# A change to a kernel

A Trainium2 kernel in raw Bass. Each change is traced through the code before it is run; then its result is given, and at the end why.

## The inputs

The reference program's inputs, by name, type and shape:

~~~text
x: float32 [4, 256, 256]
ctx_2048: float32 [4, 64, 256]
itok_BxS_0_1023: int32 [4, 256]
L0_xattn_ln_w: float32 [256]
L0_xattn_ln_b: float32 [256]
L0_xattn_wq: float32 [2048, 256]
L0_xattn_wq_scale: float32 []
L0_xattn_q_in_scale: float32 [256]
L0_xattn_wqx: float32 [2048, 256]
L0_xattn_wqx_scale: float32 []
L0_xattn_qx_in_scale: float32 [256]
L0_xattn_wk: float32 [1024, 256]
L0_xattn_wk_scale: float32 []
L0_xattn_k_in_scale: float32 [256]
L0_xattn_wv: float32 [1024, 256]
L0_xattn_wv_scale: float32 []
L0_xattn_v_in_scale: float32 [256]
L0_xattn_w_kv_x: float32 [2048, 256]
L0_xattn_qln_w: float32 [128]
L0_xattn_qln_b: float32 [128]
L0_xattn_kln_w: float32 [128]
L0_xattn_kln_b: float32 [128]
L0_xattn_qxln_w: float32 [128]
L0_xattn_qxln_b: float32 [128]
L0_xattn_kxln_w: float32 [128]
L0_xattn_kxln_b: float32 [128]
L0_xattn_wproj: float32 [256, 4096]
L0_xattn_proj_w_scale: float32 []
L0_xattn_proj_in_scale: float32 []
L0_xattn_proj_smooth: float32 [4096]
L0_ffn_gate_weight: float32 [32, 256]
L0_ffn_gate_up_proj: float32 [32, 192, 256]
L0_ffn_down_proj: float32 [32, 256, 96]
L0_ffn_similarity: float32 [32, 32]
L1_xattn_W_kvc: float32 [256, 64]
L1_xattn_W_dq: float32 [256, 96]
L1_xattn_W_uq: float32 [96, 2048]
L1_xattn_W_qr: float32 [96, 1024]
L1_xattn_W_uk: float32 [64, 2048]
L1_xattn_W_kr: float32 [64, 64]
L1_xattn_W_uv: float32 [64, 2048]
L1_xattn_W_o: float32 [2048, 256]
L1_ffn_wq_gate: int32 [704, 256]
L1_ffn_s_gate: float32 [704]
L1_ffn_wq_up: int32 [704, 256]
L1_ffn_s_up: float32 [704]
L1_ffn_wq_down: int32 [256, 704]
L1_ffn_s_down: float32 [256]
~~~

## The kernel

This version passes the check below. Parts that the changes do not touch are left out, as marked.

~~~python
from contextlib import ExitStack
import concourse.bass as bass
from concourse import mybir
import numpy as np
ALU = mybir.AluOpType
ACT = mybir.ActivationFunctionType
F32 = mybir.dt.float32
FR = mybir.dt.float32r
BF = mybir.dt.bfloat16
U16 = mybir.dt.uint16
U32 = mybir.dt.uint32
I32 = mybir.dt.int32
X = mybir.AxisListType.X
PE, AC, DV, PO, SP = "pe", "ac", "dv", "po", "sp"
EPS = 1e-5
NEG = 1e30
class Queues:
    LIMIT = 3000
    def __init__(self, nc, ctx):
        self.nc, self.ctx = nc, ctx
        self.q = {e: [] for e in (PE, AC, DV, PO, SP)}
# ... lines 22 to 25 left out
    def do(self, e, fns, waits=()):
        if e not in self.sem or self.n[e] >= self.LIMIT:
            self.sem[e], self.n[e] = self.fresh(f"s_{e}_"), 0
        self.n[e] += 1
        self.q[e].append(("run", tuple(w for w in waits if w), fns if isinstance(fns, list) else [fns], self.sem[e], 1))
        return (self.sem[e], self.n[e])
# ... lines 32 to 38 left out
    def play(self, e, eng):
        seen = {}
        for kind, waits, what, s, inc in self.q[e]:
            for ws, wv in waits:
                if seen.get(ws.name, 0) < wv:
                    eng.wait_ge(ws, wv)
                    seen[ws.name] = wv
            if kind == "run":
                for f in what:
                    ins = f(eng)
                ins.then_inc(s, inc)
            elif kind == "dma":
                eng.dma_start(what[0], what[1]).then_inc(s, inc)
class Ring:
    def __init__(self, n, base=0, users=None):
        self.n, self.at, self.base = n, 0, base
        self.users = [list(u) for u in users] if users else [[] for _ in range(n)]
    def take(self):
        i = self.at % self.n
        self.at += 1
        w, self.users[i] = self.users[i], []
        return i + self.base, w
    def free(self, i, *tokens):
        self.users[i - self.base] += tokens
def program(nc, A, out, stages=4):
    ctx = ExitStack()
    Q = Queues(nc, ctx)
    do = Q.do
    def bcast(ap, shape):
        return ap.to_broadcast(shape) if hasattr(ap, "to_broadcast") else ap.broadcast_to(shape)
    with ctx:
# ... lines 70 to 76 stand in the diff
        st = sb("st", [128, 8, 6], F32)
        mv = sb("mv", [128, 8, 2], F32)
        rs = sb("rs", [128, 8], F32)
        xn = sb("xn", [128, 8, 256], F32)
        xin = A["x"].rearrange("(c p) d -> p c d", p=128)
        t_x = [Q.dma(SP, [(xt[:, 4 * h:4 * h + 4, :], xin[:, 4 * h:4 * h + 4, :])]) for h in range(2)]
        t_id = Q.dma(AC, [(idf[:], A["idf"])])
        t_ctx = Q.dma(AC, [(ctxT[:], A["ctxT"].rearrange("(k p) t -> p k t", p=128))])
        NWS = 3
        NWS = 3
        wst = [sb(f"wst{i}", [128, 2, 256], F32) for i in range(NWS)]
        wring = Ring(NWS)
        state = {}
        ve = sb("ve", [128, 8], F32)
        nt = sb("nt", [128, 8], F32)
        dring = Ring(2)
        def newton(y, v, n, t):
            t = do(DV, lambda e: e.tensor_tensor(n, y, y, ALU.mult), [t])
            t = do(DV, lambda e: e.tensor_tensor(n, n, v, ALU.mult), [t])
            t = do(DV, lambda e: e.tensor_scalar(n, n, -0.5, 1.5, ALU.mult, ALU.add), [t])
            return do(DV, lambda e: e.tensor_tensor(y, y, n, ALU.mult), [t])
        def layernorm(src, ready, dst, chunks=range(8)):
            c0_, c1_ = chunks[0], chunks[-1] + 1
            for c in chunks:
                t = do(DV, lambda e, c=c: e.bn_stats(st[:, c, :], src[:, c, :]), ready)
            for c in chunks:
                t_mv = do(DV, lambda e, c=c: e.bn_aggr(mv[:, c, :], st[:, c, :]), [t])
            t = do(DV, lambda e: e.tensor_scalar(ve[:, c0_:c1_], mv[:, c0_:c1_, 1], EPS, None, ALU.add), [t_mv])
# ... lines 105 to 109 left out
        def rsqrt(v, y, n, ready, eng):
            t = do(DV, lambda e: e.tensor_scalar(v, v, EPS, None, ALU.add), ready)
            t = do(DV, lambda e: e.tensor_scalar(y.bitcast(I32), v.bitcast(I32), 1, None, ALU.logical_shift_right), [t])
            t = do(DV, lambda e: e.tensor_scalar(y.bitcast(I32), y.bitcast(I32), -1.0, float(0x5F3759DF), ALU.mult, ALU.add), [t])
            for _ in range(3):
                t = do(eng, lambda e: e.tensor_tensor(n, y, y, ALU.mult), [t])
                t = do(eng, lambda e: e.tensor_tensor(n, n, v, ALU.mult), [t])
                t = do(eng, lambda e: e.tensor_scalar(n, n, -0.5, 1.5, ALU.mult, ALU.add), [t])
                t = do(eng, lambda e: e.tensor_tensor(y, y, n, ALU.mult), [t])
            return t
        def split(src, hi, lo, ready, users, eh=AC, el=DV):
            if eh == AC:
                th = do(AC, lambda e: e.activation(hi, src, ACT.Copy), [*ready, *users])
            else:
                th = do(eh, lambda e: e.tensor_copy(hi, src), [*ready, *users])
            tl = do(el, lambda e: e.tensor_tensor(lo, src, hi.bitcast(F32), ALU.subtract), [*ready, th, *users])
            return [th, tl]
        def ln_batch(bb, ready, n=1):
            cs, b2 = range(2 * bb, 2 * bb + 2 * n), slice(2 * bb, 2 * bb + 2 * n)
            for c in cs:
                t = do(DV, lambda e, c=c: e.bn_stats(st[:, c, :], xt[:, c, :]), ready)
# ... lines 131 to 133 left out
            for c in cs:
                t_ = do(DV, lambda e, c=c: e.tensor_scalar(xn[:, c, :], xt[:, c, :], mv[:, c, 0:1], rs[:, c:c + 1],
                                                           ALU.subtract, ALU.mult), [t])
            return t_
        def turn_batch(bb, t_n, evac):
            b, w = banks.take()
            t = do(PE, [lambda e, b=b, k=k, ci=ci: e.transpose(
# ... lines 141 to 145 left out
        def turn(src, t_src, evac, halves=(0, 1)):
            for h in halves:
                for k in range(2):
                    b, w = banks.take()
                    t = do(PE, [lambda e, b=b, c=c, k=k: e.transpose(PS[:, b, (c % 4) * 128:(c % 4 + 1) * 128],
# ... lines 151 to 170 left out
        def keys():
            td1 = Q.dma(SP, [(wdq[:], A["wdq"]), (wkvc[:], A["wkvc"]), (wkr[:], A["wkr"]), (tb_[:], A["rope"])])
# ... lines 173 to 177 left out
            t = do(PE, [lambda e, b=b, k=k: e.matmul(PS[0:64, b, 0:256], wkvc[:, k, :], ctxT[:, k, :],
# ... lines 179 to 182 left out
            t = do(PE, [lambda e, b=b, bb=bb, k=k, o=o: e.matmul(
# ... lines 184 to 190 left out
            t = do(PE, [lambda e, b=b, z=z: e.matmul(PS[:, b, z * 256:(z + 1) * 256], wkr[:, z, :], KA[0:64, :],
# ... lines 192 to 198 left out
            t = do(PO, lambda e: e.tensor_tensor(K2[:], kt[:, 0, :], kt[:, 1, :], ALU.add), [t])
# ... lines 200 to 205 left out
            td2 = Q.dma(SP, [(wuq[:], A["wuq"]), (wuk[:], A["wuk"]), (aw[:, :, 64:128], A["wqr"]), (wrt[:], A["wrt"])])
            yield
            tk["aw"] = [td2]
            for z in range(2):
                b, w = banks.take()
                t = do(PE, [lambda e, b=b, h=h: e.matmul(PS[0:96, b, h % 8 * 64:h % 8 * 64 + 64], wuq[:, h, :], wuk[:, h, :],
# ... lines 212 to 217 left out
        with c0:
# ... lines 219 to 222 left out
            t_vec = Q.dma(AC, [(vec[:], A["vec"]), (ln8[:], A["ln8"]), (smo[:], A["smo"]), (sca[:], A["sca"])])
            ivec = sb("ivec", [128, 4, 2], F32, c0)
            ismo = sb("ismo", [128, 32], F32, c0)
            sproj = sb("sproj", [128, 1], F32, c0)
            t_iv = do(DV, lambda e: e.reciprocal(ivec[:].rearrange("p a b -> p (a b)"), vec[:, 4:12]), [t_vec])
            t_is = do(DV, lambda e: e.reciprocal(ismo[:, :], smo[:, :]), [t_vec])
            t_sp = do(DV, lambda e: e.tensor_tensor(sproj[:], sca[:, 4:5], sca[:, 5:6], ALU.mult), [t_vec])
# ... lines 230 to 239 left out
            PH = sb("PH", [128, 8, 256], FR, c0)
            PL = sb("PL", [128, 8, 256], FR, c0)
            cat = sb("cat", [128, 8, 256], FR, c0)
# ... lines 243 to 248 left out
            t_h0 = []
            for h in range(2):
                t_h = layernorm(xt, [t_x[h]], xn, range(4 * h, 4 * h + 4))
                t_h0.append(t_h[-1])
                t_hn = layernorm(xn, [t_h[-1]], xn, range(4 * h, 4 * h + 4))
                turn(xn, [None] * (4 * h) + t_hn, ev_ln, (h,))
            def quant(y, tmpF, tmpT, dst, t_y, free):
                t = do(DV, lambda e: e.tensor_scalar(y, y, 448.0, -448.0, ALU.min, ALU.max), [*t_y])
                t = do(DV, lambda e: e.tensor_scalar(tmpF.bitcast(U16), y.bitcast(U16), 0x7F80, 0x0040,
                                                     ALU.bitwise_and, ALU.bitwise_or), [t, *free])
                t = do(DV, lambda e: e.tensor_scalar(tmpF, tmpF, 1.5 * 2.0 ** -6, None, ALU.max), [t])
                t = do(DV, lambda e: e.scalar_tensor_tensor(tmpT, tmpF, float(2 ** 20), y, ALU.mult, ALU.add), [t])
                return do(DV, lambda e: e.scalar_tensor_tensor(dst, tmpF, -float(2 ** 20), tmpT, ALU.mult, ALU.add), [t])
            t_xq = {}
            t_q = {}
            QORDER = [(h, i) for h in range(2) for i in (2, 3, 0, 1)]
            def div(n):
                h, i = QORDER[n]
                for k in range(2):
                    t_q[n] = do(AC, lambda e, k=k: e.activation(
                        tbs[:, n % 2, k, :], lnT[:, k, h * 512:(h + 1) * 512], ACT.Copy, scale=ivec[:, i, k:k + 1]),
                        [t_iv, *t_ln[h], t_xq.get(n - 2)])
            def quantise(n):
                h, i = QORDER[n]
                ts = []
                for k in range(2):
                    x_, q_, s_ = lnT[:, k, h * 512:(h + 1) * 512], tbs[:, n % 2, k, :], vec[:, 4 + 2 * i + k:5 + 2 * i + k]
                    t = do(DV, lambda e, k=k, x_=x_, q_=q_, s_=s_: e.scalar_tensor_tensor(
                        rb[:, k, :], q_, s_, x_, ALU.mult, ALU.subtract), [t_q[n], t_xq.get(n - 1)])
                    ts.append(do(DV, lambda e, k=k, q_=q_: e.scalar_tensor_tensor(
                        yb[:, k, :], rb[:, k, :], nivec[:, i, k:k + 1], q_, ALU.mult, ALU.add), [t, t_niv]))
                t_xq[n] = t_xq[h, i] = quant(yb[:], fb[:], tbs[:, n % 2, :, :], xq[i][:, :, h * 512:(h + 1) * 512], ts, [])
# ... lines 281 to 287 stand in the diff
                if scale is not None:
                    for k in range(2):
                        ts = do(PO, lambda e, i=i, k=k: e.tensor_scalar(
                            wst[i][:, k, :], wst[i][:, k, :], scale[:, k:k + 1], 1.0, ALU.mult, ALU.mult), [t, t_vec])
                    t = ts
                if eh == AC:
                    th = do(AC, lambda e, i=i: e.activation(hi, wst[i][:], ACT.Copy), [t, *users])
                else:
                    th = do(PO, lambda e, i=i: e.tensor_scalar(hi, wst[i][:], 1.0, 1.0, ALU.mult, ALU.mult), [t, *users])
                tl = do(el, lambda e, i=i: e.tensor_tensor(lo, wst[i][:], hi.bitcast(F32), ALU.subtract), [th, *users])
                wring.free(i, tl)
                return tl
            def load_w(gp, js=range(6)):
                toks = state.setdefault(("w", gp), {})
                for j in js:
# ... lines 303 to 312 stand in the diff
            NP_ = 5
            P = [sb(f"P{i}", [128, 2, 256], F32, c0) for i in range(NP_)]
            raw = sb("raw", [128, 4, 1280], F32, c0)
            raws = Ring(4)
            vr = sb("vr", [128, 8, 256], F32, c0)
            vrs = Ring(8)
            kraw = sb("kraw", [128, 2, 256], F32, c0)
            vx = sb("vx", [64, 4, 256], F32, c0)
            st6 = sb("st6", [128, 24, 6], F32, c0)
            mvq = sb("mvq", [128, 2, 20, 2], F32, c0)
            rsq = sb("rsq", [128, 2, 20], F32, c0)
            ntq = sb("ntq", [128, 20], F32, c0)
            mvk = sb("mvk", [128, 4, 2], F32, c0)
            rsk = sb("rsk", [128, 4], F32, c0)
            kxT = sb("kxT", [128, 2, 256], F32, c0)
            sm = [sb(f"sm{i}", [128, 3, 8], F32, c0) for i in range(NP_)]
            smr = Ring(NP_)
            NPT = 4
            PT = [sb(f"PT{i}", [128, 2, 256], F32, c0) for i in range(NPT)]
            ptr = Ring(NPT)
            yT = sb("yT", [128, 8, 256], BF, c0)
            yt = yb[:].rearrange("p a b -> p (a b)").bitcast(F32)
            yF = fb[:, 0, :]
            slot, vslot, t_st = {}, {}, {}
            SEG = [[(0, 0, 512, 0)], [(1, 512, 512, 0)], [(2, 1024, 256, 0), (3, 1280, 256, 256)]]
            def P1(gp, c, j):
                if (gp, c) not in slot:
# ... lines 340 to 347 left out
                for s, w0, n, o in SEG[j]:
                    for k in range(2):
                        for i, W in enumerate((WH, WL)):
                            fns.append(lambda e, s=s, k=k, W=W, w0=w0, n=n, o=o, b=b, i=i: e.matmul(
                                PS[:, b, o:o + n], xq[s][:, k, tc], W[:, k, w0:w0 + n],
                                start=(k == 0 and i == 0), stop=(k == 1 and i == 1)))
                t = do(PE, fns, [*w, *[t_xq[c // 4, s] for s, _, _, _ in SEG[j]], tw[2 * j], tw[2 * j + 1]])
# ... lines 355 to 364 left out
            def ST(gp, c, j):
# ... lines 366 to 369 left out
                for h in hs:
                    ts = do(DV, lambda e, h=h: e.bn_stats(st6[:, o + h, :], raw[:, r, h * 128:(h + 1) * 128]),
                            [state["ev", gp, c, j], state.get(("st", o, j))])
                for h in hs:
                    ta = do(DV, lambda e, h=h: e.bn_aggr(mvq[:, par, o + h, :], st6[:, o + h, :]),
                            [ts, state.get(("nm", gp * 4 + c // 2 - 2))])
                state["st", o, j] = ta
                t_st[gp, c, j] = ta
            def NM(s):
# ... lines 379 to 383 left out
                for h in (8, 9, 0, 1, 2, 3, 4, 5, 6, 7):
                    for ci in range(2):
                        v = raw[:, slot[gp, 2 * bb + ci], h * 128:(h + 1) * 128]
                        tn = do(PO, lambda e, v=v, ci=ci, h=h: e.tensor_scalar(
                            v, v, mvq[:, par, ci * 10 + h, 0:1], rsq[:, par, ci * 10 + h:ci * 10 + h + 1],
                            ALU.add, ALU.mult), [t])
                        state["nmh", s, ci, h] = tn
                state["nm", s] = tn
            def KX(gp):
                i, w = wring.take()
                td = Q.dma(SP, [(wst[i][:], A["wkvx"][gp, :, :, 0:256])], w)
                b, w = banks.take()
                t = do(PE, [lambda e, c=c, k=k, b=b: e.matmul(
# ... lines 397 to 399 left out
                state["kx", gp] = do(AC, lambda e, b=b: e.activation(kraw[:].rearrange("p a b -> p (a b)"), PS[:, b, :], ACT.Copy),
                                     [t, *state.get("kraw", [])])
                banks.free(b, state["kx", gp])
            def KS(gp):
                for i in range(4):
                    ts = do(DV, lambda e, i=i: e.bn_stats(st6[:, 20 + i, :], kraw[:, i // 2, (i % 2) * 128:(i % 2 + 1) * 128]),
                            [state["kx", gp], state.get("st2")])
                for i in range(4):
                    ta = do(DV, lambda e, i=i: e.bn_aggr(mvk[:, i, :], st6[:, 20 + i, :]), [ts, state.get("kn")])
# ... lines 409 to 411 left out
                for i in range(4):
                    v = kraw[:, i // 2, (i % 2) * 128:(i % 2 + 1) * 128]
                    t2 = do(PO, lambda e, v=v, i=i: e.tensor_scalar(v, v, mvk[:, i, 0:1], rsk[:, i:i + 1],
                                                                   ALU.add, ALU.mult), [t])
                state["kn"] = t2
            def KT(gp):
                b, w = banks.take()
                tp = do(PE, [lambda e, b=b, i=i: e.transpose(
# ... lines 420 to 422 left out
                te = do(AC, lambda e, b=b: e.activation(kxT[:].rearrange("p a b -> p (a b)"), PS[:, b, :], ACT.Identity,
                                                        scale=ln8[:, 6:7], bias=ln8[:, 7:8]),
                        [tp, *state.get(("kxu", gp - 1), [])])
                banks.free(b, te)
                state["kxT", gp] = te
            def VX(gp):
                i, w = wring.take()
                td = Q.dma(SP, [(wst[i][:], A["wkvx"][gp, :, :, 256:512])], w)
                tv = []
                for j in range(2):
                    b, w = banks.take()
                    t = do(PE, [lambda e, q=q, k=k, b=b: e.matmul(
                        PS[0:64, b, (q % 2) * 256:(q % 2 + 1) * 256], ctxT[:, k, q * 64:(q + 1) * 64], wst[i][:, k, :],
                        start=(k == 0), stop=(k == 1)) for q in (2 * j, 2 * j + 1) for k in range(2)], [*w, td])
                    tv.append(do(AC, lambda e, b=b, j=j: e.activation(
                        vx[:, 2 * j:2 * j + 2, :].rearrange("p a b -> p (a b)"), PS[0:64, b, :], ACT.Copy),
                        [t, *state.get(("vxu", gp - 1), [])]))
# ... lines 440 to 442 left out
            def P2(s, j):
# ... lines 444 to 451 left out
                tp = do(PE, fns, [*w, *[state["nmh", s, ci, 2 * j + 1] for ci in range(2)], t_id])
# ... lines 453 to 455 left out
                te = do(AC, lambda e, b=b: e.activation(
                    dst[:, o:o + 2, :].rearrange("p a b -> p (a b)"), PS[:, b, :], ACT.Identity,
                    scale=ln8[:, v:v + 1], bias=ln8[:, v + 1:v + 2]), [tp, *t_l8, *state.get(("qu", s - 2), [])])
# ... lines 459 to 464 left out
            def scores(u):
# ... lines 466 to 470 left out
                t = do(PE, [lambda e, b=b, c=c: e.matmul(
# ... lines 472 to 475 left out
                for c in range(2):
                    tx = do(AC, lambda e, b=b, c=c: e.activation(
                        P[i][:, c, :], PS[:, b, c * 256:(c + 1) * 256], ACT.Exp,
                        bias=sm[i][:, 0, c:c + 1], accum_out=sm[i][:, 1, c:c + 1]), [tm, *w])
                banks.free(b, tx)
                state.setdefault(("qu", s), []).append(t)
                return i, tx
            def norm(u, st_):
                i, tx = st_
                tr = do(DV, lambda e: e.reciprocal(sm[i][:, 2, 0:2], sm[i][:, 1, 0:2]), [tx])
# ... lines 486 to 489 left out
            def turn_p(u, st_):
# ... lines 491 to 494 left out
                t = do(PE, [lambda e, b=b, c=c, tc=tc: e.transpose(
# ... lines 496 to 505 left out
            def times_v(u, st_):
# ... lines 507 to 511 left out
                t = do(PE, [lambda e, b=b, tc=tc: e.matmul(
# ... lines 513 to 517 left out
                ty = do(AC, lambda e, b=b: e.activation(
                    yT[:, h, :], PS[:, b, 0:256], ACT.Copy, scale=ismo[:, k:k + 1]), [t, t_is, state.get(("q8", s - 1, h // 2))])
                banks.free(b, ty)
                state["yt", s, h] = ty
# ... lines 522 to 524 left out
            def x_scores(u):
# ... lines 526 to 530 left out
                t = do(PE, [lambda e, b=b, h=h, c=c: e.matmul(
# ... lines 532 to 534 left out
                state.setdefault(("qu", s), []).append(t)
                state.setdefault(("kxu", gp), []).append(t)
# ... lines 537 to 544 left out
            def x_norm(u, st_):
                i, tx = st_
                p3 = P[i][:].rearrange("p a b -> p (a b)").rearrange("p (j t) -> p j t", t=64)
                tm = do(DV, lambda e: e.tensor_reduce(sm[i][:, 1, :], p3, X, ALU.add), [tx])
# ... lines 549 to 551 left out
            def x_turn(u, st_):
                i, tn = st_
                zs = []
                for g in range(2):
                    z, zw = ptr.take()
                    b, bw = banks.take()
                    t = do(PE, [lambda e, b=b, j=j, g=g: e.transpose(
                        PS[0:64, b, j * 128:(j + 1) * 128],
                        P[i][:].rearrange("p a b -> p (a b)")[:, (4 * g + j) * 64:(4 * g + j + 1) * 64],
                        idf[:, :]) for j in range(4)], [*bw, tn])
                    dst = PT[z][0:64].rearrange("p a b -> p (a b)")
                    if 4 + g in PTDV:
                        te = do(DV, lambda e, b=b, dst=dst: e.tensor_copy(dst, PS[0:64, b, :]), [t, *zw])
                    else:
                        te = do(AC, lambda e, b=b, dst=dst: e.activation(dst, PS[0:64, b, :], ACT.Copy), [t, *zw])
                    zs.append((z, te))
                    banks.free(b, te)
                smr.free(i, t)
                return zs
            def x_times_v(u, zs):
                s, _ = u
                gp, bb = s // 4, s % 4
                for g, (z, te) in enumerate(zs):
                    b, bw = banks.take()
                    t = do(PE, lambda e, b=b, g=g, z=z: e.matmul(
                        PS[:, b, :], vx[:, bb, g * 128:(g + 1) * 128], PT[z][0:64].rearrange("p a b -> p (a b)"),
                        start=True, stop=True), [*bw, te, *state["vx", gp]])
                    ptr.free(z, t)
                    for h in range(2):
                        k = 8 * gp + 4 + 2 * g + h
                        ty = do(AC, lambda e, b=b, h=h, k=k, g=g: e.activation(
                            yT[:, 4 + 2 * g + h, :], PS[:, b, h * 256:(h + 1) * 256], ACT.Copy, scale=ismo[:, k:k + 1]),
                            [t, t_is, state.get(("q8", s - 1, 2 + g))])
                        state["yt", s, 4 + 2 * g + h] = ty
                    banks.free(b, ty)
                state.setdefault(("vxu", gp), []).append(t)
# ... lines 588 to 610 stand in the diff
            VX(0)
            load_w(0, (4, 5, 0, 1, 2, 3))
            div(0)
            div(1)
            KS(0)
            quantise(0)
            quantise(1)
            for n, j in enumerate(PARTS):
                for c in range(4):
                    P1(0, c, j)
                if n < 2:
                    quantise(2 + n)
                for c in (0, 1) if n == 2 else range(4):
                    ST(0, c, j)
            KT(0)
            NM(0)
            for c in (2, 3):
                ST(0, c, PARTS[2])
            NM(1)
            quantise(4)
            quantise(5)
            for j in P2ORDER:
                P2(0, j)
            xv = xq[0], xq[1]
            def x_split(b, t):
                bb = state["xs"]
                cols = slice(bb * 256, (bb + 1) * 256)
                ps = PS[:, b, :].rearrange("p (k t) -> p k t", k=2)
                return split(ps, xv[0][:, :, cols], xv[1][:, :, cols], [t], state["lastP1"])
            def moe_load(j, el):
                i = j % 6
                v = lambda W: W[:].rearrange("p a b -> p (a b)")[:, i * 512:(i + 1) * 512].rearrange("p (a b) -> p a b", a=2)
                state["gu", j] = pieces(A["wgu"][j].rearrange("p g k m -> p g (k m)"), v(WH), v(WL),
                                        state["lastP1"] if j < 6 else state["guu", j - 6], None, AC, el)
            def dn_load(j):
# ... lines 646 to 648 left out
                users = state["lastP1"] if j < 8 else state["dnu", j - 8]
                t = Q.dma(SP, [(dst_[i][:], A["wdn"][j])], w)
                th = do(PO, lambda e: e.tensor_scalar(hi, dst_[i][:], 1.0, 1.0, ALU.mult, ALU.mult), [t, *users])
# ... lines 652 to 655 left out
            def flow(u):
                for n in range(len(line) - 1, -1, -1):
                    u_, k, st_ = line[n]
                    x = u_[1] == 4
                    if k == 2:
                        (x_times_v if x else times_v)(u_, st_)
                        line.pop(n)
                    elif k == 1:
                        line[n] = (u_, 2, (x_turn if x else turn_p)(u_, st_))
                    else:
                        line[n] = (u_, 1, (x_norm if x else norm)(u_, st_))
                if u:
                    line.insert(0, (u, 0, (x_scores if u[1] == 4 else scores)(u)))
            def filler(s, k):
                gp = s // 4
                if s == 0 and k < 2:
                    quantise(6 + k)
                if s + 2 < STEPS:
                    g2, b2 = (s + 2) // 4, (s + 2) % 4
                    if k < 3:
                        for c in (2 * b2, 2 * b2 + 1):
                            P1(g2, c, PARTS[k])
                        if b2 == 3 and g2 < 3:
                            load_w(g2 + 1, (2 * PARTS[k], 2 * PARTS[k] + 1))
                    if 0 < k < 4:
                        for c in (2 * b2, 2 * b2 + 1):
                            ST(g2, c, PARTS[k - 1])
                    if k == 3:
                        NM(s + 2)
# ... lines 685 to 691 stand in the diff
                    KS(gp + 1)
                if s % 4 == 0 and 0 < s < STEPS:
                    if k == 2:
# ... lines 695 to 713 stand in the diff
                        moe_load(k, PO)
                        dn_load(k)
                    if s == 16 and k == 0:
# ... lines 717 to 724 stand in the diff
                    next(key)
                for k in range(5):
                    flow((s, k))
                    filler(s, k)
            for k in range(5):
                flow(None)
# ... lines 731 to 736 stand in the diff
        def fence(tokens):
            for e in (PE, AC, DV, PO, SP):
                Q.wait(e, tokens)
        def split_turn(t_src, hi, lo, toks):
            def ev(k, h, b, t):
                ts = split(PS[:, b, :], hi[:, k, h * 512:(h + 1) * 512], lo[:, k, h * 512:(h + 1) * 512], [t], [])
                toks.extend(ts)
                return ts[1]
            turn(xn, t_src, ev)
        def gated(c, xh, xl, name, held, nb=3):
            r4, hr = Ring(4, 0, held[:4]), Ring(nb)
            sg, hf = ([sb(f"{name}{n}{i}", [128, 512], F32, c) for i in range(nb)] for n in ("sg", "hf"))
            hh, hl = ([sb(f"{name}{n}{i}", [128, 512], FR, c) for i in range(nb)] for n in ("hh", "hl"))
            begun = set()
            def front(W, h, waits):
                out_ = []
                cols = slice(h * 512, (h + 1) * 512)
                for gu in range(2):
                    b, w = r4.take()
                    ops = [(k, wi, a) for k in range(2) for wi, a in ((0, xh), (0, xl), (1, xh))]
                    fns = [lambda e, b=b, k=k, wi=wi, a=a, n=n, gu=gu: e.matmul(
                        PS[:, b, :], W[wi][:, gu, k, :], a[:, k, cols], start=(n == 0), stop=(n == 5))
                        for n, (k, wi, a) in enumerate(ops)]
                    out_ += [b, do(PE, fns, [*w, *waits])]
                return out_
            def down(h, i, D, waits, last=False):
                first = h not in begun
                begun.add(h)
                fns = []
                for cc in range(4):
                    ch = 4 * h + cc
                    for p, (a, w) in enumerate(((hh, 0), (hh, 1), (hl, 0))):
                        fns.append(lambda e, a=a, w=w, ch=ch, cc=cc, p=p: e.matmul(
                            PS[:, 4 + ch // 2, ch % 2 * 256:ch % 2 * 256 + 256], a[i][:, cc * 128:(cc + 1) * 128],
                            D[w], start=(first and p == 0 and ch % 2 == 0), stop=(last and p == 2),
                            skip_group_check=True))
                t = do(PE, fns, [*waits, *([w for b in (4 + 2 * h, 5 + 2 * h) for w in held[b]] if first else [])])
                hr.free(i, t)
                return t
            return r4, hr, sg, hf, hh, hl, front, down
        end = [state["x", bb][0] for bb in range(4)]
        wuq = sl("wuq", [128, 16, 96])
        wuk = sl("wuk", [128, 16, 64])
        aw = sl("aw", [96, 16, 128])
        wrt = sl("wrt", [96, 1024])
        Bp = sl("Bp", [128, 8, 256])
        c1 = ExitStack()
# ... lines 784 to 790 stand in the diff
                sel = sb("m_sel", [96, 3072], BF, c1)
                gst = sb("m_gst", [128, 64], F32, c1)
                gh = sb("m_gh", [128, 2, 32], FR, c1)
                gl = sb("m_gl", [128, 2, 32], FR, c1)
                bd = sb("m_bd", [128, 128], F32, c1)
                pr = sb("m_pr", [128, 8, 32], F32, c1)
                s8 = sb("m_s8", [128, 8], F32, c1)
                v8 = sb("m_v8", [128, 8, 8], F32, c1)
                i8 = sb("m_i8", [128, 8, 8], U32, c1)
                i8f = sb("m_i8f", [128, 64], F32, c1)
                OH = sb("m_OH", [128, 64, 32], F32, c1)
                OT = sb("m_OT", [128, 8, 128], F32, c1)
                RR = sb("m_RR", [128, 8, 128], F32, c1)
                tmp = [sb(f"m_tmp{i}", [128, 512], F32, c1) for i in range(2)]
                cand = sb("m_cand", [128, 32, 4], F32, c1)
                best = sb("m_best", [128, 32], F32, c1)
                e4 = sb("m_e4", [128, 32, 4], F32, c1)
                fi = sb("m_fi", [128, 32], F32, c1)
                ge = sb("m_ge", [128, 32], F32, c1)
                wa = sb("m_wa", [128, 32], F32, c1)
                co = sb("m_co", [128, 8, 8], F32, c1)
                ac_ = sb("m_ac", [128, 8, 4], F32, c1)
                cw = sb("m_cw", [128, 8, 32], F32, c1)
                c3 = sb("m_c3", [128, 8, 96], BF, c1)
                cwT = sb("m_cwT", [96, 1024], BF, c1)
                t_g = Q.dma(SP, [(gst[:], A["gate"]), (cst[:], A["cst"]), (idb[:], A["idb"]), (sel[:], A["sel"])])
                t_z = do(DV, lambda e: e.memset(bd[:], 0.0))
                t_bd = Q.dma(SP, [(bd[32 * j:32 * j + 32, 32 * j:32 * j + 32], A["sim"]) for j in range(4)], [t_z])
                iota, i48 = cst[:, 0:32], cst[:, 32:36]
                next(key)
                tx = [t for bb in range(4) for t in state["xs", bb]]
                tgs = split(gst[:], gh[:].rearrange("p a b -> p (a b)"), gl[:].rearrange("p a b -> p (a b)"), [t_g], [])
                t = do(DV, lambda e: e.scalar_tensor_tensor(tmp[0][:, 0:128], idf[:, :], -1.0, bd[:], ALU.mult, ALU.mult), [t_bd, t_id])
                t = do(DV, lambda e: e.tensor_tensor(bd[:], bd[:], tmp[0][:, 0:128], ALU.add), [t])
                t_bd = do(DV, lambda e: e.tensor_tensor(bd[:], bd[:], idf[:, :], ALU.add), [t])
                def router():
# ... lines 827 to 836 left out
                    t = do(PE, fns, [*w, *tx, *tgs])
# ... lines 838 to 843 left out
                    t = do(DV, lambda e: e.tensor_reduce(s8[:], pr[:], X, ALU.add), [t])
# ... lines 845 to 853 left out
                    t = do(DV, lambda e: e.tensor_reduce(s8[:], v8[:], X, ALU.add), [tv])
# ... lines 855 to 859 left out
                    for hh_ in range(2):
                        b, w = banks.take()
                        t = do(PE, [lambda e, b=b, c=c: e.transpose(
# ... lines 863 to 869 left out
                    for hh_ in range(2):
                        b, w = banks.take()
                        t = do(PE, [lambda e, b=b, c=c: e.matmul(
# ... lines 873 to 878 left out
                    for c in range(8):
# ... lines 880 to 884 left out
                        tc_[c % 2] = do(DV, lambda e, c=c: e.tensor_reduce(
                            cand[:, c * 4:c * 4 + 4, :].rearrange("p a b -> p (a b)"), tmp[c % 2][:].rearrange("p (q e) -> p q e", e=32), X, ALU.add), [t])
# ... lines 887 to 899 left out
                    t = do(DV, lambda e: e.tensor_reduce(ac_[:], e4[:].rearrange("p (c j) i -> p c i j", j=4), X, ALU.add), [t])
                    t = do(DV, lambda e: e.tensor_tensor(co[:, :, 0:4], v8[:, :, 0:4], ac_[:], ALU.add), [t])
                    t = do(DV, lambda e: e.tensor_tensor(OH[:], OH[:], up(co[:].rearrange("p a b -> p (a b)"), 32), ALU.mult), [t, t2])
                    t = do(DV, lambda e: e.tensor_reduce(cw[:], OH[:].rearrange("p (c r) e -> p c e r", r=8), X, ALU.add), [t])
# ... lines 904 to 911 left out
                    t = do(PE, [lambda e, c=c, pb=pb: e.transpose(pb[:, c * 128:(c + 1) * 128], c3[:, c, :], idb[:, :])
# ... lines 913 to 917 left out
                r4, hr, sg, hf, hh, hl, front, down = gated(c1, xh, xl, "m_", low + [[]] * 4, 2)
# ... lines 919 to 924 left out
                ur = Ring(2)
                t_pre = {}
                def gu_of(j):
                    v = lambda W: W[:].rearrange("p a b -> p (a b)")[:, j % 6 * 512:j % 6 * 512 + 512].rearrange(
# ... lines 929 to 932 left out
                def fronted(j, h):
                    bg, tg, bu, tu = front(gu_of(j), h, [state["gu", j], *[t for bb in (2 * h, 2 * h + 1) for t in state["xs", bb]]])
                    state.setdefault(("guu", j), []).append(tu)
# ... lines 936 to 946 left out
                def weighed(j, h):
# ... lines 948 to 950 left out
                    tcb = do(PE, lambda e: e.matmul(PS[:, b, :], sel[:, j * 128:(j + 1) * 128],
# ... lines 952 to 963 left out
                    if (j, h) == (NPRE, 0):
                        state["wo"] = Q.dma(AC, [(wuv, A["wuv"]), (wo, A["wo"])], [t])
                    return j, h, i, split(hf[i][:], hh[i][:], hl[i][:], [t], hw)
                def multiplied(u, last=False):
                    j, h, i, t_h = u
                    waits = [*t_h, state["dn", j], *([w for us in banks.users for w in us] if j == 0 else [])]
                    t = down(h, i, dn_of(j), waits, last)
                    state.setdefault(("dnu", j), []).append(t)
# ... lines 972 to 987 left out
                def settle(h, t_y):
                    for bb in (2 * h, 2 * h + 1):
                        xv = xt[:, 2 * bb:2 * bb + 2, :].rearrange("p a b -> p (a b)")
                        end[bb] = do(DV, lambda e, bb=bb, xv=xv: e.tensor_tensor(xv, PS[:, 4 + bb, :], xv, ALU.add), [t_y])
                    if stages > 2:
# ... lines 993 to 1006 left out
                for z in range(4):
                    b, w = r4.take()
                    t = do(PE, [lambda e, b=b, p=p, o=o: e.matmul(
# ... lines 1010 to 1016 left out
        with c2:
            if stages > 2:
                banks = Ring(8, 0, [*r4.users, *[[t] for t in end]])
# ... lines 1020 to 1022 left out
                t_fs = Q.dma(SP, [(fsc[:], A["fsc"])])
                cl = ExitStack()
                with cl:
# ... lines 1026 to 1032 left out
                    t_seg = Q.dma(SP, [(seg[:], A["seg"])])
# ... lines 1034 to 1039 left out
                    fh, fl = (W[:].rearrange("p a b -> p (a b)").rearrange("p (j n) -> p j n", j=6) for W in (WH, WL))
# ... lines 1041 to 1043 left out
                    for j in range(9):
                        i, w = wring.take()
                        if j < 6:
                            src, hi, lo = A["fgu"][j], fh[:, j, :], fl[:, j, :]
                        else:
                            q_ = 2 * (j - 6)
                            src, hi, lo = A["fdn"][:, q_ * 256:q_ * 256 + 512], \
# ... lines 1051 to 1054 left out
                        t = do(PO, lambda e, wf=wf: e.tensor_scalar(wf, wf.bitcast(I32), -128.0, 1.0, ALU.add, ALU.mult), [td])
# ... lines 1056 to 1060 left out
                    def compress(bb):
# ... lines 1062 to 1065 left out
                        t = do(PE, [lambda e, b=b, k=k: e.matmul(PS[0:96, b, 0:256], wdq[:, k, :], x2T[:, k, cols],
# ... lines 1067 to 1071 left out
                    def queries(bb, part):
                        i = bb % 2
                        for kind, p in [("A", p) for p in range(8)][4 * part:4 * part + 4] if part < 2 else [("B", p) for p in range(4)]:
                            dst, tab = (QA[i], 0) if kind == "A" else (QB[i], 256)
                            b, w = banks.take()
                            t = do(PE, [lambda e, b=b, hh=hh, p=p, kind=kind: e.matmul(
                                PS[:, b, hh * 256:(hh + 1) * 256],
                                aw[:, 2 * p + hh, :] if kind == "A" else wrt[:, (2 * p + hh) * 128:(2 * p + hh + 1) * 128],
                                qcT[:, bb * 256:(bb + 1) * 256], start=True, stop=True) for hh in range(2)],
                                [*w, t_qc[bb], *tk["aw"]])
                            te = do(DV, lambda e, b=b, p=p, dst=dst, tab=tab: e.tensor_tensor(
                                dst[:, 2 * p:2 * p + 2, :], PS[:, b, :].rearrange("p (a t) -> p a t", a=2),
                                tb_[:, tab:tab + 256].unsqueeze(1).to_broadcast([128, 2, 256]), ALU.mult),
                                [t, tk["tb"], *qu.get(bb - 2, [])])
                            tq.setdefault(bb, []).append(te)
                            banks.free(b, te)
                    def mask():
# ... lines 1089 to 1095 left out
                        tk["mk"] = do(DV, lambda e: e.tensor_scalar(mk[:], mk[:], NEG, -NEG, ALU.mult, ALU.add), [t])
                    def soft(c):
# ... lines 1098 to 1101 left out
                        for z in range(2):
                            b, w = banks.take()
                            fns = []
                            for p in range(4 * z, 4 * z + 4):
                                fns.append(lambda e, b=b, p=p: e.matmul(
                                    PS[:, b, p % 4 * 128:p % 4 * 128 + 128], QB[bb % 2][:, p, cc:cc + 128],
                                    KZ[:, bb, :, :].rearrange("p a t -> p (a t)"), start=True, stop=False, skip_group_check=True))
                                for o in range(2):
                                    fns.append(lambda e, b=b, p=p, o=o: e.matmul(
                                        PS[:, b, p % 4 * 128 + o * 64:p % 4 * 128 + o * 64 + 64], QA[bb % 2][:, 2 * p + o, cc:cc + 128],
                                        KA[:, bb * 64:(bb + 1) * 64], start=False, stop=True, skip_group_check=True))
                            t = do(PE, fns, [*w, *tq[bb], *tk["kz"]])
                            ms.append(do(DV, lambda e, b=b, z=z: e.scalar_tensor_tensor(
                                S_[:, z * 512:(z + 1) * 512].rearrange("p (h t) -> p h t", h=8),
                                PS[:, b, :].rearrange("p (h t) -> p h t", h=8), float(1.0 / np.sqrt(np.float32(192.0))),
                                mk[:, c, :].unsqueeze(1).to_broadcast([128, 8, 64]), ALU.mult, ALU.add),
                                [t, tk["mk"], *su.get(i, [])]))
                            banks.free(b, ms[-1])
                        qu.setdefault(bb, []).append(t)
# ... lines 1121 to 1125 left out
                    def scaled(c):
                        i = c % 2
                        s3 = S[i][:].rearrange("p (h t) -> p h t", h=16)
                        t = do(DV, lambda e: e.tensor_reduce(s16[i][:, 1, :], s3, X, ALU.add), [sx[c]])
# ... lines 1130 to 1132 left out
                    def turned(c):
                        ci = c % 2
                        for z in range(2):
                            b, w = banks.take()
                            t = do(PE, [lambda e, b=b, p=p: e.transpose(
                                PS[:, b, p % 4 * 128:p % 4 * 128 + 128], S[ci][:, p * 128:(p + 1) * 128], idf[:, :])
                                for p in range(4 * z, 4 * z + 4)], [*w, ts_[c]])
                            tp_.setdefault(c // 2, []).append(do(AC, lambda e, b=b, z=z: e.activation(
# ... lines 1141 to 1144 left out
                    def values(bb):
                        for z in range(4):
                            b, w = banks.take()
                            t = do(PE, lambda e, b=b, z=z: e.matmul(
                                PS[:, b, :], BDK[:, bb, :], PT1[:, 2 * z:2 * z + 2, :].rearrange("p a b -> p (a b)"),
                                start=True, stop=True), [*w, *tp_[bb], tk["bk"]])
                            te_.setdefault(bb, []).append(do(AC, lambda e, b=b, z=z: e.activation(
# ... lines 1152 to 1155 left out
                    def project(bb):
                        b, w = banks.take()
                        t = do(PE, [lambda e, b=b, ci=ci, p=p: e.matmul(
# ... lines 1159 to 1161 left out
                        xv = xt[:, 2 * bb:2 * bb + 2, :].rearrange("p a b -> p (a b)")
                        end[bb] = do(DV, lambda e, b=b: e.tensor_tensor(xv, PS[:, b, :], xv, ALU.add), [t, tk["ln", bb]])
                        banks.free(b, end[bb])
                        if stages > 3:
# ... lines 1166 to 1178 left out
                    for bb in range(4):
# ... lines 1180 to 1194 left out
                        if bb and stages > 3:
# ... lines 1196 to 1199 left out
                if stages > 3:
                    for e_ in (AC, DV):
                        Q.wait(e_, t_end)
                    r4, hr, fsg, fhf, fhh, fhl, front, down = gated(c2, xq[0], xq[1], "f_", banks.users)
                    old, banks = banks, Ring(1, 7, [banks.users[7]])
# ... lines 1205 to 1214 left out
                    def f_end(bb, t_y):
                        xv, nv = xt[:, 2 * bb:2 * bb + 2, :], xn[:, 2 * bb:2 * bb + 2, :]
# ... lines 1217 to 1219 left out
                        end[bb] = do(DV, lambda e: e.tensor_tensor(xv, xv, nv, ALU.add), [t])
                    order = [(j, h) for h in range(2) for j in range(3)] + [(j, h) for j in range(3, 6) for h in range(2)]
                    pend = None
                    for n, (j, h) in enumerate(order):
                        if n == 2:
                            f_split(3)
                            old.users[7] = banks.users[0]
# ... lines 1227 to 1237 left out
        t_out = [Q.dma(SP, [(xo[:, 4 * h:4 * h + 4, :], xt[:, 4 * h:4 * h + 4, :])], end[2 * h:2 * h + 2]) for h in range(2)]
# ... lines 1239 to 1250 left out
        def _(e):
            Q.play(PE, e)
# ... lines 1253 to 1255 left out
def layout(v):
# ... lines 1257 to 1263 left out
    two = lambda a: a.reshape(2, 128).T
    o["vec"] = f(np.concatenate([two(g[L + n]) for n in (
# ... lines 1266 to 1276 left out
    wp = g[L + "wproj"].reshape(256, 2, 4, 4, 128)
    o["wproj"] = f(wp.transpose(2, 4, 1, 3, 0).reshape(4, 128, 8, 256))
# ... lines 1279 to 1320 left out
def kernel(**inputs):
# ... lines 1322 to 1325 left out
    A = {n: nc.dram_tensor(f"in_{n}", a.shape, mybir.dt.from_np(a.dtype), kind="ExternalInput").ap()
         for n, a in arrays.items()}
    out = nc.dram_tensor("out_x", (1024, 256), F32, kind="ExternalOutput").ap()
    program(nc, A, out)
    r = run_bass_kernel_spmd(nc, [{f"in_{n}": a for n, a in arrays.items()}], core_ids=[0])
    return r.results[0]["out_x"].reshape(4, 256, 256)
~~~

## The check

Each version is built for the chip and then run in the instruction-level simulator with its race detector on. The run must end, and the outputs must be finite and agree with the reference within bounds. A version can fail by a data race, a semaphore race, a deadlock, NaN or inf, wrong values, a read of memory that it has not written, or a refusal by the build. The simulator fills memory that was never written with NaN and refuses most reads of bytes that still belong to an earlier tile.

## Change 1, to the kernel above

~~~diff
--- before.py
+++ after.py
@@ -70,7 +70,7 @@
         def sb(name, shape, dt, c=ctx):
             return c.enter_context(nc.sbuf_tensor(name, shape, dt))
         PS = ctx.enter_context(nc.psum_tensor("PS", [128, 8, 512], F32))
-        banks = Ring(8)
+        banks, obank = Ring(7), Ring(1, 7)
         xt = sb("xt", [128, 8, 256], F32)
         idf = sb("idf", [128, 128], F32)
         ctxT = sb("ctxT", [128, 2, 256], F32)
@@ -281,7 +281,6 @@
                 if n + 2 < 8:
                     div(n + 2)
             w_users = [[] for _ in range(6)]
-            p_users = []
             def pieces(src, hi, lo, users, scale=None, eh=PO, el=PO):
                 i, w = wring.take()
                 t = Q.dma(SP, [(wst[i][:], src)], w)
@@ -303,10 +302,9 @@
                     s, o = (0, 0, 1, 1, 2, 3)[j], slice(j * 256, (j + 1) * 256)
                     toks[j] = pieces(A["wall"][gp, :, :, o], WH[:, :, o], WL[:, :, o], w_users[j], vec[:, 4 + 2 * s:6 + 2 * s])
                     w_users[j] = []
-            def load_p(gp, js=range(4), eh=AC, el=DV):
-                state.setdefault(("p", gp), []).extend(
-                    pieces(A["wproj"][gp, :, 2 * j:2 * j + 2, :], PH[:, 2 * j:2 * j + 2, :], PL[:, 2 * j:2 * j + 2, :],
-                           list(p_users), None, eh, el) for j in js)
+            def load_p(gp, j, users, eh=AC, el=DV):
+                state.setdefault(("p", gp), {})[j] = pieces(
+                    A["wproj"][gp, :, 2 * j:2 * j + 2, :], PH[:, 2 * j:2 * j + 2, :], PL[:, 2 * j:2 * j + 2, :], users, None, eh, el)
             qT = [sb(f"qT{i}", [128, 4, 256], F32, c0) for i in range(2)]
             qxT = [sb(f"qxT{i}", [128, 4, 256], F32, c0) for i in range(2)]
             kT = [sb(f"kT{i}", [128, 2, 256], F32, c0) for i in range(2)]
@@ -588,23 +586,26 @@
             PTDV = ()
             def QO(s, p):
                 two = lambda v: v[:, 2 * p:2 * p + 2, :].rearrange("p a b -> p (a b)")
-                state["q8", s, p] = quant(two(yT), yF, yt, two(cat), [state["yt", s, 2 * p + 1]], [state.get("catu")])
-            def OP(s):
+                state["q8", s, p] = quant(two(yT), yF, yt, two(cat), [state["yt", s, 2 * p + 1]], [state.get(("catu", p))])
+            def OP(s, p):
                 gp, bb = s // 4, s % 4
-                b, w = banks.take()
-                t = do(PE, [lambda e, b=b, c=c, j=j, W=W: e.matmul(
+                if p == 0:
+                    state["ob", s] = obank.take()
+                b, w = state["ob", s]
+                t = do(PE, [lambda e, c=c, j=j, W=W: e.matmul(
                     PS[:, b, c * 256:(c + 1) * 256], cat[:, j, c * 128:(c + 1) * 128], W[:, j, :],
-                    start=(j == 0 and W is PH), stop=(j == 7 and W is PL))
-                    for c in range(2) for j in range(8) for W in (PH, PL)],
-                    [*w, state["q8", s, 3], *state["p", gp]])
-                state["catu"] = t
-                if bb == 3:
-                    p_users[:] = [t]
-                xv = xt[:, 2 * bb:2 * bb + 2, :].rearrange("p a b -> p (a b)")
-                tx = do(DV, lambda e, b=b: e.scalar_tensor_tensor(xv, PS[:, b, :], sproj[:, 0:1], xv, ALU.mult, ALU.add),
-                        [t, t_sp, *t_h0] + state.get(("x", bb), []))
-                banks.free(b, tx)
-                state["x", bb] = [tx]
+                    start=(j == 0 and W is PH and c == 0), stop=(j == 7 and W is PL), skip_group_check=True)
+                    for c in range(2) for j in (2 * p, 2 * p + 1) for W in (PH, PL)],
+                    [*(w if p == 0 else []), state["q8", s, p], state["p", gp][p]])
+                state["catu", p] = t
+                if bb == 3 and gp < 3:
+                    load_p(gp + 1, p, [t])
+                if p == 3:
+                    xv = xt[:, 2 * bb:2 * bb + 2, :].rearrange("p a b -> p (a b)")
+                    tx = do(DV, lambda e: e.scalar_tensor_tensor(xv, PS[:, b, :], sproj[:, 0:1], xv, ALU.mult, ALU.add),
+                            [t, t_sp, *t_h0] + state.get(("x", bb), []))
+                    obank.free(b, tx)
+                    state["x", bb] = [tx]
             STEPS = 16
             PARTS = (2, 0, 1)
             KX(0)
@@ -685,7 +686,8 @@
                 if s + 1 < STEPS and k < 5:
                     P2(s + 1, P2ORDER[k])
                 if s == 0 and k > 2:
-                    load_p(0, (2 * k - 6, 2 * k - 5))
+                    load_p(0, 2 * k - 6, [])
+                    load_p(0, 2 * k - 5, [])
                 if s % 4 == 3 and gp < 3 and k == 2:
                     KX(gp + 1)
                 if s % 4 == 3 and gp < 3 and k == 4:
@@ -695,19 +697,25 @@
                         KT(gp)
                     elif k == 3:
                         VX(gp)
+                if s > 1 and k < 2:
+                    OP(s - 2, 2 + k)
                 if s > 1 and k == 0:
-                    OP(s - 2)
-                if s and k != 1:
-                    QO(s - 1, max(0, k - 1))
+                    QO(s - 2, 3)
+                if s and k in (1, 2, 4):
+                    QO(s - 1, (None, 0, 1, None, 2)[k])
+                if s and k in (2, 3):
+                    OP(s - 1, k - 2)
                 if s == STEPS and k == 4:
-                    OP(s - 1)
+                    QO(s - 1, 3)
+                    OP(s - 1, 2)
+                    OP(s - 1, 3)
                 if s == 13 and k == 4:
                     state["lastP1"] = [t for u in w_users for t in u]
                 if s > 13 and stages > 1:
                     bb = s - 14
-                    if k == 1:
+                    if k == 2:
                         state["ln", bb] = ln_batch(bb, state["x", bb])
-                    elif k == 3:
+                    elif k == 4:
                         state["xs"] = bb
                         state["xs", bb] = turn_batch(bb, state["ln", bb], x_split)
                     if s == 15:
@@ -717,8 +725,6 @@
                         moe_load(5, PO)
                     if s == 16 and k < 3:
                         dn_load(5 + k)
-                if s % 4 == 1 and 1 < s < STEPS and k > 0:
-                    load_p(gp, (k - 1,))
             key = keys()
             for s in range(STEPS):
                 if s == 12 and stages > 1:
@@ -731,6 +737,7 @@
                 if stages > 1 and k == 1:
                     next(key)
                 filler(STEPS, k)
+            if stages > 1:
                 state["ln", 3] = ln_batch(3, state["x", 3])
                 state["xs"] = 3
                 state["xs", 3] = turn_batch(3, state["ln", 3], x_split)
@@ -784,7 +791,7 @@
         with c1:
             if stages > 1:
                 fence([*end, (Q.sem[PO], Q.n[PO])] if Q.n.get(PO) else end)
-                low, banks = banks.users[:4], Ring(4, 4, banks.users[4:])
+                low, banks = banks.users[:4], Ring(4, 4, banks.users[4:] + obank.users)
                 xh, xl = xq[0], xq[1]
                 cst = sb("m_cst", [128, 32 + 4], F32, c1)
                 idb = sb("m_idb", [128, 128], BF, c1)
~~~

### Trace

1. The hunks, in order.
- `banks, obank = Ring(7), Ring(1, 7)`: the general ring covers PSUM banks 0 to 6, and bank 7 is a ring of one.
- `p_users` is deleted.
- `load_p` takes one part `j` and an explicit `users`, and stores its token in a dict under `("p", gp)`.
- `QO` waits on `("catu", p)`. `OP(s, p)` does two of the eight `j` per call, sets one `start` per bank, passes `skip_group_check`, loads the next group's weights itself, and evacuates at `p == 3`.
- The group-0 loads become two calls each for k = 3 and 4.
- The filler schedule of QO and OP is rewritten, and `ln_batch`/`turn_batch` move to k = 2 and 4.
- The group load at `s % 4 == 1` is removed.
- The final `ln_batch(3)` leaves the `for k` loop.
- The c1 bank ring gets `banks.users[4:] + obank.users`.

2. Ring arithmetic. `Ring(1, 7)` gives `take()` i = 0 and returns 7; `free(7, tx)` appends to `users[0]`. At c1, `banks.users` has 7 lists: `[:4]` is banks 0 to 3, and `[4:]` is 4, 5, 6 plus obank's list for 7. That makes four lists for `Ring(4, 4, ...)`, each on its own bank. `multiplied` waits on every list for j = 0, so bank 7's last reader is included. In c2 the ring is rebuilt from `r4.users` and `end`, which this change does not reach.

3. Could seven banks instead of eight let a take come round before the earlier holder's `free` has been emitted, returning an empty wait list? The holders whose code is printed in full (KX, KT, `x_turn`, `x_times_v`) free inside the same call, one or two takes at most. `scores` also frees in its own call. The `ev_ln` and `turn_batch` evacuations are left out, as is P1's tail. Nothing printed holds a bank across seven takes. The one long holder, OP, has its own bank.

4. Bank 7's lifetime. At step s the order is OP(s-2,2) at k=0, OP(s-2,3) at k=1, OP(s-1,0) at k=2 and OP(s-1,1) at k=3.
- Step 1: OP(0,0) takes with w = [], then OP(0,1).
- Step 2: OP(0,2), then OP(0,3), whose `tx` is freed. At k=2, OP(1,0) takes and waits `tx`.
- Step 16: OP(14,2), OP(14,3), OP(15,0), OP(15,1), and at k=4 OP(15,2) and OP(15,3).

Takes and frees strictly alternate. Parts 1 to 3 do not wait on w, but part 0 did, and matmuls start and complete in program order (the Trainium skill, "TensorE: Matmul & The Clock Gate"). The DV read waits t of part 3, and nothing writes the bank until the next part 0 has waited for `tx`. No bank conflict arises here.

5. Accumulation bits. Part 0 runs c=0 with j=0 PH `start=True`, then j=0 PL, j=1 PH and PL, then c=1 with `start=False`. "PSUM — Partial Sum Buffer" says the first clears the written bits of the whole 2 KiB bank over the quadrants written, here all four. The c=1 first matmul therefore finds clear bits in columns 256 to 511 and overwrites; the later ones add. Had c=1 also used `start`, columns 0 to 255 would have lost their bits between parts; the added `c == 0` prevents that. Parts 1 to 3 never start. Matmuls between parts with `start` hit banks 0 to 6, outside this zero region. Each column receives 8 × 2 products, the same sum as before. `skip_group_check=True` already appears in `down` in the same pattern.

6. Is `cat` part p written and consumed in order? QO(s-1,p) is emitted at step s: p=0 at k=1, p=1 at k=2, p=2 at k=4, and p=3 at step s+1 k=0. OP(s-1,0) at k=2 follows QO 0; OP(s-1,1) at k=3 follows QO 1; OP(s-1,2) at s+1 k=0 follows QO 2. OP(s-1,3) at s+1 k=1 follows QO 3. Every `state["q8", s, p]` key exists at lookup. At step 16, k=4 emits QO(15,2), QO(15,3), OP(15,2), OP(15,3) in that order.

7. Overwriting `cat`: QO(s-1,p) needs OP(s-2,p)'s token in `("catu", p)`. For p=0, 1 it dates from step s-1 k=2, 3. For p=2 it comes from step s k=0, before k=4. For p=3, QO(s-2,3) at step s k=0 finds OP(s-3,3) from step s-1 k=1. In each case it is the newest reader. The wait is on the `tmpF` op, and the `dst` write follows through the chain of tokens.

8. `yT` as QO's source. Unit (s,k) has scores at its own flow and `times_v` three flows later, so x unit (15,4) lands at drain k=2, before QO(15,2). QO moved only later than its old slots (0, 2, 3, 4 to 1, 2, 4, and 0 of the next step), so producers have been emitted. Does the delay leave an overwrite unprotected? Writers use `state.get(("q8", s - 1, ...))`, which would silently give None. With units 0 to 3 taken as heads 0 to 3 (the mapping line is left out), heads 0 and 1 of step s are written at k = 3, 4, after q8[s-1,0] at k=1. Heads 2, 3 come at step s+1 k = 0, 1, after q8[s-1,1]. `x_times_v` comes at step s+1 k=2, after q8[s-1,2] (step s k=4) and q8[s-1,3] (step s+1 k=0). All are found.

9. Projection weights. Group 0 parts 0, 1 load at k=3 and 2, 3 at k=4 of step 0; the first use is OP(0,0) at step 1. For group 1, OP(3,0) at step 4 k=2 calls `load_p(1, 0, [t])`, and so on to OP(3,3) at step 5 k=1; OP(4,0) at step 5 k=2 finds `state["p", 1][0]`. Part j's only PE readers are OP(.., j), and t covers the older ones by PE order. `th` waits t on AC, `tl` on DV waits `th` and t, and OP waits `tl`. The last load is for gp = 3, under `gp < 3`. Each `wst` slot that these loads use is taken and freed inside `pieces`, so the ring of 3 stays sound.

10. Deadlock: every wait names a token already emitted, and each queue plays in emission order, so no cycle can form. The nested load's SP DMA waits only on the slot's earlier user.

11. `xt` and layer norm. ln_batch(0) at step 14 k=2 follows OP(12,3) at k=1; bb=1 and 2 repeat this at 15 and 16. bb=3 runs after the loop, after OP(15,3). `state["xs"]` is 2 at step 16 k=4, then 3. Formerly the bb=3 lines ran on every k; the final run was the meaningful one, so running once loses nothing. `lastP1` was set at step 13.

12. The c1 fence reuses c0's memory. `end[3]` is `tx` of OP(15,3), whose wait covers PE's reads of `cat`, PH and PL. AC's PH writes lie behind `tl`, DV's work precedes it, and PO has its own token. No wait from the removed blocks is missing. The lambda bodies use OP's local `b` and `xv`, which are fixed per call. Other users of `p_users` or plain `state["catu"]` would be in left-out lines; none is printed.

13. Weighing: no printed line fails. The riskiest new access is the partial sum kept in bank 7 across other work, and `yT`/`cat` reuse under the later schedule comes next. The first is closed by `banks, obank = Ring(7), Ring(1, 7)`, together with `[*(w if p == 0 else [])` and `start=(j == 0 and W is PH and c == 0)`, the second by `state.get(("catu", p))` for `cat` and `state.get(("q8", s - 1, ...))` for `yT`. The remaining doubt is in unseen evacuations under a seven-bank ring. The forecast is a pass.

Verdict before the run: it passes the check (chance of passing: 90 in 100).

### Result

The version passed the check.

## Why change 1 passed

A near version failed with a data race:

~~~text
PsumBankConflict: PSUM bank conflict (core 0): PE WRITE(PS) and the earlier Activation READ(PS) both use PSUM bank 2, partitions 0-31, and nothing orders them: the earlier instruction is Activation instruction #122 and engine PE is only synchronized with Activation instructions through #120.
Prior Instruction I-495 : ACT Activation wait:S[s_pe_8]>=76 out=[dt.float32@qxT0_set+512:[[1024, 128], [1, 512]]] in=[dt.float32@PS_set+1024:[[4096, 128], [1, 512]], dt.float32@ln8_set+5:[[8, 128], [1, 1]], dt.float32@ln8_set+4:[[8, 128], [1, 1]], 0] func=ActivationFunctionType.Identity  update:S[s_ac_7]++1
[cut]
~~~

From that version to this one:

~~~diff
--- before.py
+++ after.py
@@ -71,5 +71,5 @@
             return c.enter_context(nc.sbuf_tensor(name, shape, dt))
         PS = ctx.enter_context(nc.psum_tensor("PS", [128, 8, 512], F32))
-        banks = Ring(8)
+        banks, obank = Ring(7), Ring(1, 7)
         xt = sb("xt", [128, 8, 256], F32)
         idf = sb("idf", [128, 128], F32)
@@ -282,5 +282,4 @@
                     div(n + 2)
             w_users = [[] for _ in range(6)]
-            p_users = []
             def pieces(src, hi, lo, users, scale=None, eh=PO, el=PO):
                 i, w = wring.take()
@@ -592,5 +591,5 @@
                 gp, bb = s // 4, s % 4
                 if p == 0:
-                    state["ob", s] = banks.take()
+                    state["ob", s] = obank.take()
                 b, w = state["ob", s]
                 t = do(PE, [lambda e, c=c, j=j, W=W: e.matmul(
@@ -606,5 +605,5 @@
                     tx = do(DV, lambda e: e.scalar_tensor_tensor(xv, PS[:, b, :], sproj[:, 0:1], xv, ALU.mult, ALU.add),
                             [t, t_sp, *t_h0] + state.get(("x", bb), []))
-                    banks.free(b, tx)
+                    obank.free(b, tx)
                     state["x", bb] = [tx]
             STEPS = 16
@@ -793,5 +792,5 @@
             if stages > 1:
                 fence([*end, (Q.sem[PO], Q.n[PO])] if Q.n.get(PO) else end)
-                low, banks = banks.users[:4], Ring(4, 4, banks.users[4:])
+                low, banks = banks.users[:4], Ring(4, 4, banks.users[4:] + obank.users)
                 xh, xl = xq[0], xq[1]
                 cst = sb("m_cst", [128, 32 + 4], F32, c1)
~~~

The easiest break is the accumulator that `OP` now keeps open from part 0 at k=2 to part 3 at k=1 of the next step. `Ring.take` empties a bank's user list and hands banks out by counter alone. It does not know whether the last holder has called `free`. A bank held across a full turn of the ring is therefore handed out again with an empty wait list, and parts 1 to 3 wait on no bank users at all, by `*(w if p == 0 else [])`.

The near version did this with `state["ob", s] = banks.take()` from `Ring(8)`. Its message shows an Activation read of bank 2 (`PS_set+1024`) into `qxT0`, the evacuation in `P2`. A PE write follows it, and PE is synchronized only through Activation #120 while the read is #122. The write is likely a later `OP` part; the message does not name it.

Here `banks, obank = Ring(7), Ring(1, 7)` gives bank 7 to `OP` alone. `obank.free(b, tx)` is called before the next part 0 takes it, and that part waits for `tx`. `banks.users[4:] + obank.users` carries the token on.

The unordered pair is the message's finding. That engines must be kept apart by bank and quadrant is the rule of "PSUM — Partial Sum Buffer".

The trace in hindsight. The forecast was right. Steps 3 and 4 decided it: an early re-take returns an empty wait list, and `OP` has its own bank whose takes and frees alternate. Two statements are false. Step 3 says "holders whose code is printed in full (KX, KT"; both have left-out lines in their PE instructions, though their take and free are printed. Step 8 says "QO moved only later"; part 1 stayed at k=2, and only parts 0, 2 and 3 moved. Steps 3 and 8 rested partly on left-out lines: the evacuations of `ev_ln`, `turn_batch` and `P1`, and the head mapping. The pass settles those doubts for this simulator run; the chip was not run.

To carry over. When an accumulation is split into parts with other work between them, check whether its PSUM bank comes from a round-robin ring that can come back to it before `free`, and whether the later parts wait on that bank's users.
